# A change to a kernel

A Trainium2 kernel in Tile for eight cores. Each change is traced through the code before it is run; then its result is given, and at the end why.

## The inputs

From the reference program:

~~~python
kernel_name = 'mk_perceiver_d1_seqx_r2_171e0f'
~~~

The reference program's inputs, by name, type and shape, before any split over the cores:

~~~text
x: bfloat16 [16, 64, 512]
ctx_1024: bfloat16 [16, 1601, 512]
L0_xattn_Wq: bfloat16 [512, 512]
L0_xattn_Wk: bfloat16 [512, 512]
L0_xattn_Wv: bfloat16 [512, 512]
L0_xattn_Wp: bfloat16 [512, 512]
L0_xattn_bp: bfloat16 [512]
L0_attn_Wq: bfloat16 [512, 512]
L0_attn_bq: bfloat16 [512]
L0_attn_Wk: bfloat16 [512, 512]
L0_attn_bk: bfloat16 [512]
L0_attn_Wv: bfloat16 [512, 512]
L0_attn_bv: bfloat16 [512]
L0_attn_Wo: bfloat16 [512, 512]
L0_attn_bo: bfloat16 [512]
L0_ffn_W_fc: bfloat16 [2048, 512]
L0_ffn_W_proj: bfloat16 [512, 2048]
~~~

## The kernel

This version passes the check below.

~~~python
from fractions import Fraction
import ml_dtypes
import numpy as np
import concourse.bass as bass
from concourse import mybir
from concourse.kernels.custom_comms.operand import DstId, remote_transfer
from concourse.libnrt import CoreAddress, get_dma_mask_from_physical, logical_to_physical_core_id
from concourse.masks import make_identity
B3 = ("core_a", "core_b", "hbm")
BF = mybir.dt.bfloat16
F32 = mybir.dt.float32
AF = mybir.ActivationFunctionType
OP = mybir.AluOpType
NH, HD, D, NQ, NK, NB = 16, 32, 512, 64, 1601, 2
FF = 2048
EPS = 1e-5
SC = HD ** -0.5
SUM_RANGE = 1e13
def input_shard_spec():
    return {"x": (B3, None, None), "ctx_1024": (B3, None, None)}
def lif_thresholds(beta=Fraction(9, 10), thr=Fraction(1), steps=5):
    pieces = [(None, None, Fraction(0), Fraction(0), 0)]
    for _ in range(steps):
        new = []
        for lo, hi, a, c, n in pieces:
            cuts = [lo]
            if a > 0:
                t = (thr - c) / a
                if (lo is None or t > lo) and (hi is None or t < hi):
                    cuts.append(t)
            cuts.append(hi)
            for l, h in zip(cuts, cuts[1:]):
                fired = (a > 0 and l is not None and a * l + c >= thr) or (a == 0 and c > thr)
                a2, c2 = beta * a + 1, beta * c - (thr if fired else 0)
                t = (thr - c2) / a2
                if (l is None or t > l) and (h is None or t < h):
                    new.append((l, t, a2, c2, n))
                    new.append((t, h, a2, c2, n + 1))
                else:
                    new.append((l, h, a2, c2, n + (l is not None and a2 * l + c2 >= thr)))
        pieces = new
    out = []
    for (_, h, _, _, n), (l, _, _, _, m) in zip(pieces, pieces[1:]):
        assert h == l and m >= n
        out += [float(h)] * (m - n)
    assert len(out) == steps and pieces[0][4] == 0
    return out
def tables():
    bf = ml_dtypes.bfloat16
    bias = -(2.0 ** np.linspace(-4.0, -0.3, NH))[:, None] * np.arange(NQ)[None, :]
    E = np.repeat(np.exp(bias).reshape(2, 2, 4, NQ).transpose(1, 3, 0, 2).reshape(128, 8)[:, :, None], HD, axis=2).astype(bf)
    ind = np.zeros((4, 128), bf)
    ali = np.zeros((4, 4, 2, NQ), bf)
    for half in range(2):
        a = np.stack([np.stack([bias[4 * (2 * gh + half) + r] for gh in range(2)]) for r in range(4)]) / SC
        hi = a.astype(bf)
        ali[half], ali[2 + half] = hi, (a - hi.astype(np.float64)).astype(bf)
        ind[half, half * 64:half * 64 + 64] = ind[2 + half, half * 64:half * 64 + 64] = 1
    sel = np.zeros((128, 2, NQ), bf)
    for r in range(4):
        for gh in range(2):
            sel[32 * r + gh, gh, :] = 1
    return {"E": E, "ind": ind, "ali": ali, "sel": sel}
def kernel(tc, ins, outs):
    nc = tc.nc
    PS = bass.MemoryType.PSUM
    x, ctx = ins["x"], ins["ctx_1024"]
    cf = ctx.rearrange("b s d -> (b s) d")
    xf = x.rearrange("b s d -> (b s) d")
    taus = lif_thresholds()
    consts = tables()
    with (
        tc.tile_pool(name="w", bufs=1) as wp,
        tc.tile_pool(name="work", bufs=1) as wk,
        tc.tile_pool(name="pt", bufs=3) as ptp,
        tc.tile_pool(name="pm", bufs=3, space=PS) as pm,
        tc.tile_pool(name="pa", bufs=1, space=PS) as pa,
    ):
        nc.scalar.preload_act_table_set("natural_log_exp_and_others")
        def wload(name, shape=(128, 4, 512)):
            return wp.tile(list(shape), BF, name=name)
        yT = wload("yT", (128, 4, NB * NK + 14))
        ytail = wload("ytail", (128, 4, 16))
        x_all = wload("x_all", (128, 512))
        x_row = wload("x_row", (128, 2, 512))
        Wk, Wv, Wq, Wp = (wload(n) for n in ("Wk", "Wv", "Wq", "Wp"))
        aq, ak, av, ao = (wload(n) for n in ("aqT", "akT", "avT", "aoT"))
        fc = wload("fcT", (128, 4, FF))
        pj = wload("pjT", (128, 16, 512))
        bor, bvE = wload("bor", (64, 512)), wload("bvE", (128, 8, HD))
        bq, bk = (wload(n, (128, 4)) for n in ("bq", "bk"))
        E, ind, ali, sel = (wload(n, c.shape) for n, c in consts.items())
        def natural(w):
            return w.rearrange("(k p) e -> p k e", p=128)
        def tr(out, in_):
            nc.sync.dma_start_transpose(out=out, in_=in_)
        def ytr(a, b):
            tr(yT[:, :, a:b], cf[a:b, :])
        wk_in = natural(ins["L0_xattn_Wk"])
        nc.scalar.dma_start(out=Wk[:, :, 0:256], in_=wk_in[:, :, 0:256])
        ytr(0, 256)
        nc.scalar.dma_start(out=Wk[:, :, 256:512], in_=wk_in[:, :, 256:512])
        ytr(256, 512)
        nc.scalar.dma_start(out=x_all[:], in_=xf)
        nc.scalar.dma_start(out=Wv[:], in_=natural(ins["L0_xattn_Wv"]))
        ytr(512, 1024)
        nc.scalar.dma_start(out=Wq[:], in_=natural(ins["L0_xattn_Wq"]))
        for a, b in ((1024, 1616), (1616, 2128), (2128, 2640), (2640, 3200)):
            ytr(a, b)
        tr(ytail[:], cf[3186:3202, :])
        nc.gpsimd.tensor_copy(yT[:, :, 3200:3202], ytail[:, :, 14:16])
        nc.sync.dma_start(out=Wp[:], in_=natural(ins["L0_xattn_Wp"]))
        nc.sync.dma_start(out=x_row[0:64], in_=x.rearrange("b s d -> s b d"))
        for b in range(2):
            nc.sync.dma_start(out=x_row[64:128, b, :], in_=ins["L0_xattn_bp"][:].partition_broadcast(64))
        nc.sync.dma_start(out=bor[:], in_=ins["L0_attn_bo"][:].partition_broadcast(64))
        for t, (n, c) in zip((E, ind, ali, sel), consts.items()):
            nc.sync.dma_start(out=t[:], in_=nc.inline_tensor(c, name="tbl_" + n)[:])
        with nc.allow_non_contiguous_dma(reason="small bias columns"):
            for t, n in ((bq, "bq"), (bk, "bk")):
                nc.sync.dma_start(out=t[:], in_=ins["L0_attn_" + n].rearrange("(k p) -> p k", p=128))
        for h in range(2):
            for a in range(2):
                c0 = (2 * a + h) * 128
                nc.sync.dma_start(out=bvE[h * 64:(h + 1) * 64, a * 4:(a + 1) * 4, :],
                                  in_=ins["L0_attn_bv"][c0:c0 + 128].partition_broadcast(64).rearrange("p (r d) -> p r d", r=4))
        nc.gpsimd.tensor_mul(bvE[:], bvE[:], E[:])
        for t, n in ((aq, "Wq"), (ak, "Wk"), (av, "Wv"), (ao, "Wo")):
            tr(t[:], ins["L0_attn_" + n][:, :])
        for i in range(4):
            tr(fc[:, :, i * 512:(i + 1) * 512], ins["L0_ffn_W_fc"][i * 512:(i + 1) * 512, :])
        for i in range(4):
            tr(pj[:, i * 4:(i + 1) * 4, :], ins["L0_ffn_W_proj"][:, i * 512:(i + 1) * 512])
        ident = wload("ident", (128, 128))
        make_identity(nc, ident[:])
        twice = wload("twice", (128, 64))
        for h in range(2):
            nc.gpsimd.tensor_copy(twice[h * 64:(h + 1) * 64, :], ident[h * 64:(h + 1) * 64, h * 64:(h + 1) * 64])
        ones = wload("ones", (128, 32))
        nc.gpsimd.memset(ones[:], 1.0)
        epsc = wp.tile([128, 1], F32, name="epsc")
        nc.gpsimd.memset(epsc[:], EPS)
        negm = wload("negm", (128, 4, 32))
        nc.gpsimd.memset(negm[:], 0.0)
        def mm(shape, dtype=F32, tag="mm"):
            return pm.tile(list(shape), dtype, tag=tag, name=tag)
        turn = [""]
        def wtile(shape, dtype, tag):
            tag = tag + turn[0]
            return wk.tile(list(shape), dtype, tag=tag, name=tag)
        def ln_apply_T(X, mv, n, tag, then=lambda: None):
            rs = wtile([n, 2], F32, "rs")
            nc.scalar.activation(rs[:, 0:1], mv[:, 1:2], AF.Ln, bias=epsc[:n, :])
            nc.scalar.activation(rs[:, 1:2], rs[:, 0:1], AF.Exp, scale=-0.5)
            xn = wtile([n, 512], BF, "xn" + tag)
            shared = turn[0] == "1" and tag == "c"
            if shared:
                nm = wtile([n, 1], F32, "nm")
                nc.vector.tensor_scalar(nm[:], mv[:, 0:1], rs[:, 1:2], -1.0, OP.mult, OP.mult)
                nc.scalar.activation(xn[:, 0:256], X[0], AF.Identity, bias=nm[:], scale=rs[:, 1:2])
            for c in range(int(shared), 2):
                nc.vector.tensor_scalar(xn[:, c * 256:(c + 1) * 256], X[c], mv[:, 0:1], rs[:, 1:2], OP.subtract, OP.mult)
            then()
            yield
            tp = mm([128, 4, n], BF)
            for k in range(4):
                nc.tensor.transpose(tp[:, k, :], xn[:, k * 128:(k + 1) * 128], ident[:n, :n])
            xT = wtile([128, 4, n], BF, "xT" + tag)
            nc.vector.tensor_copy(xT[:], tp[:])
            return xT
        def recip(out, in_, tag):
            l = wtile([128, 256], F32, tag)
            nc.scalar.activation(l[:], in_, AF.Ln)
            nc.scalar.activation(out, l[:], AF.Exp, scale=-1.0)
        KT = wload("KT", (128, 4, NK))
        V = wload("V", (128, 13, 512))
        QT = wload("QT", (128, 4, 128))
        res = [wload("res%d" % b, (128, 256)) for b in range(2)]
        def kproj(b, c):
            k0 = b * NK + c * 512
            k1 = min(k0 + 512, (b + 1) * NK)
            parts = [(k0, k1)] if b or c else [(0, 256), (256, 512)]
            for g2 in ((0, 1), (2, 3)):
                for a, e in parts:
                    for g in g2:
                        p = mm([128, 512])
                        for k in range(4):
                            nc.tensor.matmul(p[:, :e - a], lhsT=Wk[:, k, g * 128:(g + 1) * 128], rhs=yT[:, k, a:e], start=k == 0, stop=k == 3)
                        (nc.scalar.copy if g == 3 else nc.vector.tensor_copy)(KT[:, g, a - b * NK:e - b * NK], p[:, :e - a])
                        yield
        def vproj(b, t):
            k0 = b * NK + t * 128
            n = min(128, (b + 1) * NK - k0)
            p = mm([128, 512])
            for k in range(4):
                nc.tensor.matmul(p[:n, :], lhsT=yT[:, k, k0:k0 + n], rhs=Wv[:, k, :], start=k == 0, stop=k == 3)
            (nc.scalar.copy if t % 2 else nc.vector.tensor_copy)(V[:n, t, :], p[:n, :])
        def scores(b, ts):
            sc = pa.tile([128, 4, 512], F32, tag="sc", name="sc")
            for i, t in enumerate(ts):
                k0 = t * 128
                n = min(128, NK - k0)
                for g in range(4):
                    for r in range(4):
                        nc.tensor.matmul(sc[:n, r, i * 256 + g * 64:i * 256 + g * 64 + 64], lhsT=KT[r * 32:(r + 1) * 32, g, k0:k0 + n],
                                         rhs=QT[r * 32:(r + 1) * 32, g, b * 64:(b + 1) * 64], start=True, stop=True, tile_position=(r * 32, 0))
            n = min(128, NK - ts[0] * 128)
            pt = ptp.tile([128, 4, 512], BF, tag="pt", name="pt")
            w = 256 * len(ts)
            nc.scalar.activation(pt[:n, :, :w], sc[:n, :, :w], AF.Exp, scale=SC)
            if len(ts) == 1:
                return pt, pt
            ps = ptp.tile([128, 4, 256], BF, tag="ps", name="ps")
            nc.vector.tensor_add(ps[:], pt[:, :, 0:256], pt[:, :, 256:512])
            if ts[0] % 4 == 0:
                half.append(ps)
                return pt, None
            return pt, (half.pop(), ps)
        def pv(b, ts, pts, acc):
            pt, ps = pts
            for i, t in enumerate(ts):
                n = min(128, NK - t * 128)
                last = t == 12
                for g in range(4):
                    for r in range(4):
                        h = 4 * g + r
                        nc.tensor.matmul(acc[r * 32:(r + 1) * 32, g * 64:(g + 1) * 64], lhsT=V[:n, t, h * 32:(h + 1) * 32],
                                         rhs=pt[:n, r, i * 256 + g * 64:i * 256 + (g + 1) * 64], start=t == 0 and g == 0, stop=last,
                                         tile_position=(0, r * 32), skip_group_check=True)
            if last:
                owed.append(ps)
            for s in owed:
                m = n if s is ps else 128
                for r in range(4):
                    nc.tensor.matmul(acc[r * 32:(r + 1) * 32, 256:512], lhsT=ones[:m, :], rhs=s[:m, r, 0:256],
                                     start=False, stop=s is ps, tile_position=(0, r * 32), skip_group_check=True)
            owed.clear()
            if ps and t == 11:
                owed.extend(ps)
            elif ps and not last:
                both = ptp.tile([128, 4, 256], BF, tag="ps2", name="ps2")
                nc.vector.tensor_add(both[:], ps[0][:], ps[1][:])
                owed.append(both)
        accs, half, owed, fill, flag_value = {}, [], [], [], []
        bad = wp.tile([128, 1], BF, name="bad")
        nc.gpsimd.memset(bad[:], 0.0)
        flag = wp.tile([1, 1], mybir.dt.int32, name="flag")
        def xattn(b):
            pend = None
            for c in range(7):
                ts = [2 * c, 2 * c + 1] if c < 6 else [12]
                if b == 0 and c < 2:
                    yield from kproj(0, c)
                elif c % 2 == 0 and (b or c > 2):
                    yield from kproj(b, c // 2)
                if b == 0 and c == 0:
                    pro = prologue()
                    for t in range(4):
                        next(pro, None)
                        vproj(b, t)
                elif b or c > 1:
                    for t in ts:
                        vproj(b, t)
                        yield
                pt = scores(b, ts)
                if pend:
                    if b not in accs:
                        accs[b] = pa.tile([128, 512], F32, tag="acc", name="acc")
                    pv(b, *pend, accs[b])
                yield c == 6 or None
                pend = (ts, pt)
            pv(b, *pend, accs[b])
            yield
        def xattn_max(b):
            nm = wtile([64, 4, 32], BF, "nm")
            nc.vector.memset(nm[:], 0.0)
            part = wtile([64, 4], F32, "part")
            for g in range(4):
                for r in range(4):
                    for j in range(4):
                        w = min(512, NK - j * 512)
                        p = mm([64, 512])
                        nc.tensor.matmul(p[:, :w], lhsT=QT[r * 32:(r + 1) * 32, g, b * 64:(b + 1) * 64], rhs=KT[r * 32:(r + 1) * 32, g, j * 512:j * 512 + w],
                                         start=True, stop=True, tile_position=(r * 32, 0))
                        nc.vector.tensor_reduce(part[:, j:j + 1], p[:, :w], mybir.AxisListType.X, OP.max)
                    nc.vector.tensor_reduce(nm[:, r, g:g + 1], part[:], mybir.AxisListType.X, OP.max, negate=True)
            mp = mm([128, 64], BF)
            nc.tensor.transpose(mp[:], nm[:].rearrange("q r c -> q (r c)"), ident[:64, :64])
            mT = wtile([128, 64], BF, "nmT")
            nc.vector.tensor_copy(mT[:], mp[:])
            qb, mb = (wtile([128, 4, 4, 64], BF, n) for n in ("qb", "mb"))
            nc.vector.memset(qb[:], 0.0)
            for r in range(4):
                nc.vector.tensor_copy(qb[r * 32:(r + 1) * 32, :, r, :], QT[r * 32:(r + 1) * 32, :, b * 64:(b + 1) * 64])
            nc.vector.tensor_tensor(mb[:], ident[:].rearrange("p (r c) -> p c r", r=4)[:, 0:4, :].unsqueeze(3).to_broadcast([128, 4, 4, 64]),
                                    mT[:].unsqueeze(1).unsqueeze(1).to_broadcast([128, 4, 4, 64]), OP.mult)
            one = wtile([128, 128], BF, "one")
            nc.vector.memset(one[:], 1.0)
            sums = pa.tile([128, 512], F32, tag="acc", name="acc")
            vals = [mm([128, 2, 256]) for _ in range(2)]
            for c in range(7):
                ts = [2 * c, 2 * c + 1] if c < 6 else [12]
                sc = pa.tile([128, 4, 512], F32, tag="sc", name="sc")
                for i, t in enumerate(ts):
                    n = min(128, NK - t * 128)
                    for g in range(4):
                        out = sc[:n, g, i * 256:(i + 1) * 256]
                        nc.tensor.matmul(out, lhsT=KT[:, g, t * 128:t * 128 + n], rhs=qb[:, g, :, :].rearrange("p r q -> p (r q)"), start=True, stop=False)
                        nc.tensor.matmul(out, lhsT=one[:, :n], rhs=mb[:, g, :, :].rearrange("p r q -> p (r q)"), start=False, stop=True)
                pt = ptp.tile([128, 4, 512], BF, tag="pt", name="pt")
                w = 256 * len(ts)
                nc.scalar.activation(pt[:n, :, :w], sc[:n, :, :w], AF.Exp, scale=SC)
                for i, t in enumerate(ts):
                    for g in range(4):
                        nc.tensor.matmul(vals[g // 2][:, g % 2, :], lhsT=V[:n, t, g * 128:(g + 1) * 128], rhs=pt[:n, g, i * 256:(i + 1) * 256],
                                         start=t == 0 and g % 2 == 0, stop=t == 12, skip_group_check=True)
                    for r in range(4):
                        nc.tensor.matmul(sums[r * 32:(r + 1) * 32, 256:512], lhsT=ones[:n, :], rhs=pt[:n, :, i * 256 + r * 64:i * 256 + (r + 1) * 64],
                                         start=t == 0, stop=t == 12, tile_position=(0, r * 32), skip_group_check=True)
            acc = wtile([128, 512], F32, "accs")
            nc.vector.tensor_copy(acc[:, 256:512], sums[:, 256:512])
            for r in range(4):
                for g in range(4):
                    nc.vector.tensor_copy(acc[r * 32:(r + 1) * 32, g * 64:(g + 1) * 64], vals[g // 2][r * 32:(r + 1) * 32, g % 2, r * 64:(r + 1) * 64])
            accs[b] = acc
        def prologue():
            st = wtile([128, 6], F32, "st")
            nc.vector.bn_stats(st[:], x_all[:])
            mv = wtile([128, 2], F32, "mv")
            nc.vector.bn_aggr(mv[:], st[:])
            xT = yield from ln_apply_T([x_all[:, 0:256], x_all[:, 256:512]], mv, 128, "a")
            yield
            p = mm([128, 4, 128])
            for g in range(4):
                for k in range(4):
                    nc.tensor.matmul(p[:, g, :], lhsT=Wq[:, k, g * 128:(g + 1) * 128], rhs=xT[:, k, :], start=k == 0, stop=k == 3)
            nc.vector.tensor_copy(QT[:], p[:])
            yield
        def two_banks(n, w):
            t = pa.tile([128, 4, 512], F32, tag="sc", name="sc")
            return [t[:n, i, 0:w] for i in range(2)]
        def out_proj(aT, W, add, split, banks=None):
            w = 512 // split
            X = banks or [mm([64, w])[:] for _ in range(split)]
            st = wtile([64, split, 6], F32, "st2")
            for c in range(split):
                nc.tensor.matmul(X[c], lhsT=twice[:], rhs=add[:, c * w:(c + 1) * w], start=True, stop=False)
            yield
            for c in range(split):
                for g in range(4):
                    nc.tensor.matmul(X[c], lhsT=aT[:, g, :], rhs=W[:, g, c * w:(c + 1) * w], start=False, stop=g == 3)
                nc.vector.bn_stats(st[:, c, :], X[c])
            mv = wtile([64, 2], F32, "mv2")
            nc.vector.bn_aggr(mv[:], st[:].rearrange("p a b -> p (a b)"))
            return [X[c * split // 2][:, c * 256 % w:c * 256 % w + 256] for c in range(2)] + X, mv
        def v4(ap):
            return ap.rearrange("p (g q) -> p g q", g=4)
        def tail(b, redo=False):
            acc = accs[b]
            aT = wtile([128, 4, 64], BF, "aT")
            rec = wtile([128, 256], F32, "rec")
            recip(rec[:], acc[:, 256:512], "lns")
            nc.vector.tensor_tensor(aT[:], v4(acc[:, 0:256]), v4(rec[:]), OP.mult)
            if not redo:
                ext = wtile([128, 2], F32, "ext")
                nc.vector.tensor_reduce(ext[:, 0:1], acc[:, 256:512], mybir.AxisListType.X, OP.max)
                nc.vector.tensor_reduce(ext[:, 1:2], acc[:, 256:512], mybir.AxisListType.X, OP.min)
                nc.vector.scalar_tensor_tensor(bad[:], ext[:, 0:1], SUM_RANGE, bad[:], OP.is_gt, OP.add)
                nc.vector.scalar_tensor_tensor(bad[:], ext[:, 1:2], 1.0 / SUM_RANGE, bad[:], OP.is_lt, OP.add)
            x1, mv = yield from out_proj(aT, Wp, x_row[:, b, :], 1, two_banks(64, 512)[:1] if b else None)
            x1s = wtile([64, 512], F32, "x1s")
            xhl = wtile([128, 512], BF, "xhl")
            n1 = yield from ln_apply_T(x1, mv, 64, "b", lambda: (nc.scalar.copy if b else nc.vector.tensor_copy)(x1s[:], x1[2]))
            nc.gpsimd.tensor_add(x1s[:], x1s[:], bor[:])
            nc.gpsimd.tensor_copy(xhl[0:64, :], x1s[:])
            nc.gpsimd.tensor_sub(xhl[64:128, :], x1s[:], xhl[0:64, :])
            yield
            qk = []
            for w, bias, nm in ((aq, bq, "q2"), (ak, bk, "k2")):
                p = mm([128, 4, 64])
                for g in range(4):
                    for k in range(4):
                        nc.tensor.matmul(p[:, g, :], lhsT=w[:, k, g * 128:(g + 1) * 128], rhs=n1[:, k, :], start=k == 0, stop=k == 3)
                t = wtile([128, 4, 64], BF, nm)
                nc.vector.tensor_tensor(t[:], p[:], bias[:].unsqueeze(2).to_broadcast([128, 4, 64]), OP.add)
                qk.append(t)
            yield
            sq = pa.tile([128, 4, 512], F32, tag="sc", name="sc")
            for r in range(4):
                nc.tensor.matmul(sq[:, r, 0:128], lhsT=ind[:], rhs=ali[:, r, :, :], start=True, stop=False, skip_group_check=True)
            for g in range(4):
                for r in range(4):
                    h0 = (g % 2) * 64
                    nc.tensor.matmul(sq[h0:h0 + 64, r, (g // 2) * 64:(g // 2) * 64 + 64], lhsT=qk[0][r * 32:(r + 1) * 32, g, :], rhs=qk[1][r * 32:(r + 1) * 32, g, :],
                                     start=False, stop=True, tile_position=(r * 32, h0), skip_group_check=True)
            nc.vector.tensor_reduce(negm[:, :, 0:2], sq[:, :, 0:128].rearrange("p r (c k) -> p r c k", c=2), mybir.AxisListType.X, OP.max, negate=True)
            p = mm([128, 256])
            for k in range(4):
                for b2 in range(2):
                    nc.tensor.matmul(p[b2 * 64:(b2 + 1) * 64, :], lhsT=n1[:, k, :], rhs=av[:, k, :].rearrange("p (a b e) -> p b a e", a=2, b=2)[:, b2],
                                     start=k == 0, stop=k == 3, tile_position=(0, b2 * 64), skip_group_check=True)
            v2, v2f = wtile([128, 8, HD], BF, "v2"), wtile([128, 8, HD], F32, "v2f")
            nc.vector.tensor_tensor(v2f[:], p[:].rearrange("p (h d) -> p h d", h=8), E[:], OP.mult)
            nc.gpsimd.tensor_add(v2[:], v2f[:], bvE[:])
            yield
            mp = mm([128, 128], BF)
            nc.tensor.transpose(mp[:], negm[:].rearrange("p r c -> p (r c)"), ident[:])
            mT = wtile([128, 128], BF, "mT")
            nc.vector.tensor_copy(mT[:], mp[:])
            if b and not redo:
                nbad = mm([1, 1])
                nc.tensor.matmul(nbad[:], lhsT=bad[:], rhs=ones[:, 0:1], start=True, stop=True)
                nc.vector.tensor_copy(flag[:], nbad[:])
            sc = pa.tile([128, 4, 512], F32, tag="sc", name="sc")
            hs = [(a, b2, r) for a in range(2) for b2 in range(2) for r in range(4)]
            for a, b2, r in hs:
                nc.tensor.matmul(sc[b2 * 64:(b2 + 1) * 64, r, a * 64:(a + 1) * 64], lhsT=qk[1][r * 32:(r + 1) * 32, 2 * a + b2, :], rhs=qk[0][r * 32:(r + 1) * 32, 2 * a + b2, :],
                                 start=a == 0, stop=False, tile_position=(r * 32, b2 * 64), skip_group_check=True)
            yield
            for a, b2, r in hs:
                nc.tensor.matmul(sc[b2 * 64:(b2 + 1) * 64, r, a * 64:(a + 1) * 64], lhsT=sel[r * 32:(r + 1) * 32, a, :], rhs=mT[r * 32:(r + 1) * 32, b2 * 64:(b2 + 1) * 64],
                                 start=False, stop=True, tile_position=(r * 32, b2 * 64), skip_group_check=True)
            p2 = wtile([128, 4, 128], BF, "p2")
            nc.scalar.activation(p2[:], sc[:, :, 0:128], AF.Exp, scale=SC)
            yield
            o = pa.tile([128, 4, 512], F32, tag="sc", name="sc")
            for bank, lhs in ((2, E), (0, v2)):
                for a, b2, r in hs:
                    nc.tensor.matmul(o[r * 32:(r + 1) * 32, bank + b2, a * 64:(a + 1) * 64], lhsT=lhs[b2 * 64:(b2 + 1) * 64, a * 4 + r, :], rhs=p2[b2 * 64:(b2 + 1) * 64, r, a * 64:(a + 1) * 64],
                                     start=True, stop=True, tile_position=(b2 * 64, r * 32), skip_group_check=True)
            oT = wtile([128, 4, 64], BF, "oT")
            rec = wtile([128, 2, 128], F32, "rec2")
            ln2 = wtile([128, 2, 128], F32, "ln2")
            nc.scalar.activation(ln2[:], o[:, 2:4, 0:128], AF.Ln)
            nc.scalar.activation(rec[:], ln2[:], AF.Exp, scale=-1.0)
            nc.vector.tensor_tensor(oT[:].rearrange("p (a b) q -> p b a q", a=2), o[:, 0:2, 0:128].rearrange("p b (a q) -> p b a q", a=2),
                                    rec[:].rearrange("p b (a q) -> p b a q", a=2), OP.mult)
            x2, mv = yield from out_proj(oT, ao, xhl[:], b + 1)
            x5 = wtile([128, 256], F32, "x5")
            for c in range(2):
                nc.scalar.mul(x5[c * 64:(c + 1) * 64, :], x2[c], 5.0)
            n2 = yield from ln_apply_T(x2, mv, 64, "c")
            yield
            hT = wtile([128, 16, 64], BF, "hT")
            ys = []
            def ffn1(f4):
                p = mm([128, 4, 64])
                for f in range(4):
                    ff = f4 * 4 + f
                    for k in range(4):
                        nc.tensor.matmul(p[:, f, :], lhsT=fc[:, k, ff * 128:(ff + 1) * 128], rhs=n2[:, k, :], start=k == 0, stop=k == 3)
                rl = wtile([128, 4, 64], F32, "rl" + "ab"[f4 % 2])
                nc.scalar.activation(rl[:], p[:], AF.Relu)
                nc.vector.tensor_tensor(hT[:, f4 * 4:(f4 + 1) * 4, :], rl[:], p[:], OP.mult)
            w = 128 * (2 - b)
            def ffn2(f4, cs):
                if not ys:
                    ys.extend([two_banks(128, w)[0], pa.tile([128, w], F32, tag="acc", name="acc")[:]] if b else [mm([128, w])[:]])
                for c in cs:
                    for f in range(f4 * 4, f4 * 4 + 4):
                        for hf in range(2):
                            nc.tensor.matmul(ys[c][hf * 64:(hf + 1) * 64, :], lhsT=hT[:, f, :], rhs=pj[:, f, hf * 256 + c * w:hf * 256 + (c + 1) * w],
                                             start=f == 0, stop=f == 15, tile_position=(0, hf * 64), skip_group_check=True)
            def lif(c, ts):
                xs = x5[:, c * w:(c + 1) * w]
                for tau in ts:
                    nc.vector.scalar_tensor_tensor(xs, ys[c], tau, xs, OP.is_gt, OP.add)
            for st in "F0 F1 F2 F3 Y0 Y1a Y2a Y3a Y1b Y2b Y3b".split() if b else "F0 F1 F2 Y0 Y1 Y2 F3 Y3".split():
                f4 = int(st[1])
                if st[0] == "F":
                    ffn1(f4)
                else:
                    ffn2(f4, {"a": (0,), "b": (1,)}.get(st[2:], range(len(ys) or b + 1)))
                if st == "Y3a":
                    lif(0, taus[:3])
                if st not in ("Y3", "Y3b"):
                    yield
            if b == 0:
                lif(0, taus[:2])
                yield
                lif(0, taus[2:4])
                yield
                lif(0, taus[4:])
                nc.scalar.mul(res[b][:], x5[:], 0.2)
            else:
                last = wtile([128, 128], F32, "last")
                lif(1, taus[:1])
                lif(0, taus[3:4])
                lif(1, taus[1:2])
                lif(0, taus[4:])
                nc.scalar.mul(res[b][:, 0:128], x5[:, 0:128], 0.2)
                lif(1, taus[2:3])
                nc.vector.tensor_scalar(last[:], ys[1], taus[4], 0.2, OP.is_gt, OP.mult)
                lif(1, taus[3:4])
                nc.vector.scalar_tensor_tensor(res[b][:, 128:256], x5[:, 128:256], 0.2, last[:], OP.mult, OP.add)
            yield
        warm = wload("warm", (128, 512))
        nc.vector.memset(warm[:], 0.0)
        every = wload("every", (128, 8, 512))
        nc.gpsimd.memset(every[:], 0.0)
        of = outs[0].rearrange("(r b) s (h c) -> h s r b c", b=2, h=2)
        def send(cc, b):
            slot = cc.sems[b]
            cs = slice(b * 256, (b + 1) * 256)
            for arm in tc.SwitchCoreId([mybir.EngineType.Pool], n=128):
                rank = arm.logical % 8
                phys = [logical_to_physical_core_id(arm.logical - rank + r, arm.node_id_4) for r in range(8)]
                if rank == 0:
                    if b == 0:
                        cc.wait_entry_barrier(synchronizes=[every[:, 1:8, :]])
                    n = sum(get_dma_mask_from_physical(p, phys[0]).bit_count() for p in phys[1:])
                    cc.wait_inc(slot, n, acquire=[every[:, 1:8, cs]])
                else:
                    to = CoreAddress.from_physical(phys[0])
                    cc.remote_dma_fused([remote_transfer(
                        dst_ids=[DstId(rid=to.rid, pnc=to.pnc)], dma_engine_mask=get_dma_mask_from_physical(phys[rank], phys[0]),
                        remote_sem=slot.sem, src=res[b][:], dst=every[:, rank, cs])])
        def store_own(b):
            for h in range(2):
                nc.sync.dma_start(out=of[h, :, 0, b, :], in_=res[b][h * 64:(h + 1) * 64, :])
        def store(b):
            for h in range(2):
                nc.sync.dma_start(out=of[h, :, 1:8, b, :], in_=every[h * 64:(h + 1) * 64, 1:8, b * 256:(b + 1) * 256])
        PE = {mybir.EngineType.PE}
        with tc.manual_schedule(engines=PE):
            pw = mm([128, 512])
            for _ in range(8):
                nc.tensor.matmul(pw[:], lhsT=warm[:, 0:128], rhs=warm[:], start=True, stop=True)
            u0, u1 = xattn(0), xattn(1)
            for mark in u0:
                if mark:
                    break
            next(u1)
            next(u0)
            t0, t1 = tail(0), tail(1)
            def step(t, k):
                turn[0] = k
                more = next(t, False) is None
                turn[0] = ""
                return more
            for i, mark in enumerate(u1, 1):
                for _ in range([1, 3, 9, 10, 11, 13, 14, 22, 24, 28].count(i)):
                    step(t0, "0")
                if mark:
                    break
            def play(seq):
                for k in seq:
                    if k in "01":
                        step((t0, t1)[int(k)], k)
                    elif k == "v":
                        flag_value.append(nc.values_load(flag[0:1, 0:1], min_val=0, max_val=512))
                    elif k == "e":
                        next(u1)
                    elif k == "f":
                        fill.append(pa.tile([128, 512], F32, tag="acc", name="acc"))
                        warmup(1)
                    else:
                        warmup(int(k[1:]))
            def warmup(n):
                for i in range(n):
                    nc.tensor.matmul(fill[-1][:, 256:512], lhsT=warm[:, 0:128], rhs=warm[:, 0:256], start=True, stop=True, skip_group_check=True)
        both = PE | {mybir.EngineType.DVE}
        with tc.manual_schedule(engines=both):
            play("0 e 1 0 0 1 f 0 0 0 d3 1 d4 1 0 1 d2 1 1 0 1 0 v d8 1 0 d16".split())
        with tc.collective(replica_groups=[list(range(8))], shared_outs=[every[:, 1:8, :]], sems=2) as cc:
            with tc.If(flag_value[0] < 1) as safe:
                store_own(0)
                send(cc, 0)
                store(0)
                with tc.manual_schedule(engines=both):
                    play(['1', 'f', 'd2', '1', '1', '1', '1'])
                    while step(t1, "1"):
                        pass
                store_own(1)
                send(cc, 1)
                store(1)
            with safe.Else():
                turn[0] = "0"
                for b in (1, 0):
                    if b == 0:
                        for c in range(4):
                            for _ in kproj(0, c):
                                pass
                        for t in range(13):
                            vproj(0, t)
                    xattn_max(b)
                    for _ in tail(b, True):
                        pass
                turn[0] = ""
                for b in range(2):
                    store_own(b)
                    send(cc, b)
                    store(b)
~~~

## The check

Each version is built for the chip and then run in the instruction-level simulator with its race detector on. The run must end, and the outputs must be finite and agree with the reference within bounds. A version can fail by a data race, a semaphore race, a deadlock, NaN or inf, wrong values, a read of memory that it has not written, or a refusal by the build. The simulator fills memory that was never written with NaN and refuses most reads of bytes that still belong to an earlier tile. Tile gives a tile its slot at its first write; tiles of one tag take their slots in the order in which the code first writes them, while other ready work may be reordered; a deadlock over slots is found when the kernel is built.

## Change 1, to the kernel above

~~~diff
--- before.py
+++ after.py
@@ -368,6 +368,7 @@
                 nc.vector.scalar_tensor_tensor(bad[:], ext[:, 0:1], SUM_RANGE, bad[:], OP.is_gt, OP.add)
                 nc.vector.scalar_tensor_tensor(bad[:], ext[:, 1:2], 1.0 / SUM_RANGE, bad[:], OP.is_lt, OP.add)
             x1, mv = yield from out_proj(aT, Wp, x_row[:, b, :], 1, two_banks(64, 512)[:1] if b else None)
+            yield
             x1s = wtile([64, 512], F32, "x1s")
             xhl = wtile([128, 512], BF, "xhl")
             n1 = yield from ln_apply_T(x1, mv, 64, "b", lambda: (nc.scalar.copy if b else nc.vector.tensor_copy)(x1s[:], x1[2]))
@@ -436,7 +437,8 @@
             nc.vector.tensor_tensor(oT[:].rearrange("p (a b) q -> p b a q", a=2), o[:, 0:2, 0:128].rearrange("p b (a q) -> p b a q", a=2),
                                     rec[:].rearrange("p b (a q) -> p b a q", a=2), OP.mult)
             x2, mv = yield from out_proj(oT, ao, xhl[:], b + 1)
-            x5 = wtile([128, 256], F32, "x5")
+            yield
+            x5 = wk.tile([128, 256], F32, tag="rec1", name="x5") if redo else wtile([128, 256], F32, "x5")
             for c in range(2):
                 nc.scalar.mul(x5[c * 64:(c + 1) * 64, :], x2[c], 5.0)
             n2 = yield from ln_apply_T(x2, mv, 64, "c")
@@ -465,7 +467,7 @@
                 xs = x5[:, c * w:(c + 1) * w]
                 for tau in ts:
                     nc.vector.scalar_tensor_tensor(xs, ys[c], tau, xs, OP.is_gt, OP.add)
-            for st in "F0 F1 F2 F3 Y0 Y1a Y2a Y3a Y1b Y2b Y3b".split() if b else "F0 F1 F2 Y0 Y1 Y2 F3 Y3".split():
+            for st in "F0 F1 F2 F3 Y0 Y1a Y2a Y3a Y1b Y2b Y3b".split() if b else "F0 F1 F2 F3 Y0 Y1 Y2 Y3".split():
                 f4 = int(st[1])
                 if st[0] == "F":
                     ffn1(f4)
@@ -476,6 +478,10 @@
                 if st not in ("Y3", "Y3b"):
                     yield
             if b == 0:
+                if not redo:
+                    ysb = wk.tile([128, 256], F32, tag="lns1", name="ysb")
+                    nc.scalar.copy(ysb[:], ys[0])
+                    ys[0] = ysb[:]
                 lif(0, taus[:2])
                 yield
                 lif(0, taus[2:4])
@@ -539,7 +545,7 @@
                 turn[0] = ""
                 return more
             for i, mark in enumerate(u1, 1):
-                for _ in range([1, 3, 9, 10, 11, 13, 14, 22, 24, 28].count(i)):
+                for _ in range([1, 3, 3, 9, 10, 11, 13, 14, 22].count(i)):
                     step(t0, "0")
                 if mark:
                     break
@@ -561,14 +567,16 @@
                     nc.tensor.matmul(fill[-1][:, 256:512], lhsT=warm[:, 0:128], rhs=warm[:, 0:256], start=True, stop=True, skip_group_check=True)
         both = PE | {mybir.EngineType.DVE}
         with tc.manual_schedule(engines=both):
-            play("0 e 1 0 0 1 f 0 0 0 d3 1 d4 1 0 1 d2 1 1 0 1 0 v d8 1 0 d16".split())
+            play("e 1 0 1 0 1 f d9 0 d4 1 0 1 0 1 0 1 1 0 1 0 0 v 1 1 0 0 d6".split())
         with tc.collective(replica_groups=[list(range(8))], shared_outs=[every[:, 1:8, :]], sems=2) as cc:
             with tc.If(flag_value[0] < 1) as safe:
+                with tc.manual_schedule(engines=both):
+                    play("1 0 0 f d2".split())
                 store_own(0)
                 send(cc, 0)
                 store(0)
                 with tc.manual_schedule(engines=both):
-                    play(['1', 'f', 'd2', '1', '1', '1', '1'])
+                    play("1 1 1 1".split())
                     while step(t1, "1"):
                         pass
                 store_own(1)
~~~

### Trace

1. The diff, hunk by hunk.
   - A `yield` between the first `out_proj` and `x1s`: the bank `x1` (tag `mm` for b=0, `sc` for b=1) stays live over one more step.
   - A `yield` after the second `out_proj`: `x2` stays live longer. `x5` takes tag `rec1` when `redo`.
   - The b=0 stage order becomes F0–F3, then Y0–Y3.
   - For b=0 without `redo`, `ys[0]` is copied to SBUF tile `ysb`, tag `lns1`.
   - The step list in the `u1` loop goes from 10 entries to 9.
   - The `play` strings change. Two steps of `t0`, one of `t1` and a fill move into the `If`, before `store_own(0)`.

2. Steps of `tail` now:
   - 1 is `aT` and the start of `out_proj`; 2 its finish; 3 `x1s` and normalisation; 4 transposes to `n1`; 5 `qk`.
   - 6 is `sq` and `v2`; 7 `mT`, flag and the start of `sc`; 8 `p2`; 9 `o` and the start of `out_proj`; 10 its finish.
   - 11 is `x5` and normalisation; 12 `n2`; 13–16 F0–F3; 17–19 Y0–Y2.
   - For b=0, 20 is Y3, `ysb` and two thresholds; 21 two more thresholds; 22 the last threshold and `res[0]`.

3. Is `res[0]` complete before `store_own(0)`? `u1` yields 7+3+7+3+7+3+6 = 36 times, and one is taken by `next(u1)`. So i runs to 35 and all nine entries fire. The first play string holds eleven zeros, making 20, and `"1 0 0 f d2"` adds two. Step 22 writes `res[0]` ahead of `store_own(0)` and `send(cc, 0)`, so the count closes exactly.

4. Is the flag written before it is read? Nine ones come before `v`, and `t1` step 7 holds `nc.vector.tensor_copy(flag[:], nbad[:])`. Both `bad` updates are in step 1 of each tail, earlier still. The order holds.

5. Loop placement: i=1 step 1; i=3 steps 2 and 3; i=9, 10, 11 steps 4, 5, 6; i=13 step 7; i=14 step 8; i=22 step 9.
   - Can the one `sc` slot be asked for twice? `t0` holds it from step 7 to step 8. i=13 is yield 14 of `u1`, the last `kproj` yield of c=2. From there to yield 15 only `vproj` runs, on tag `mm`. `scores` comes at yield 17.
   - Step 9 creates and finishes with `o` before c=4's scores at yield 27.
   - No overlap in the loop.

6. `mm` has three slots. From i=22 `t0` holds one for `x2` (b=0, split 1) until step 11. `kproj` and `vproj` take one at a time and copy it out in the same step, so two remaining slots suffice. The open accumulation group of `x2` has its own 2 KiB bank, so no other `start=True` clears its bits; the Trainium skill's PSUM page limits the clear to the bank containing the output.

7. The play string, with live slots:
   - `e`: the last `pv`. `1`: `t1` step 1 takes `sc` through `two_banks`.
   - `0 1 0 1`: `t0` 10, `t1` 2, `t0` 11, `t1` 3. `t0` allocates no `sc` here, `x2` is released at step 11, and `t1` releases `sc` at step 3.
   - `f d9`: the `acc` slot; its earlier tile was last read in `t1` step 1.
   - `0 d4 1 0 1 0 1 0 1 1 0`: `t0` 12, `t1` 4, F0, `qk`, F1, `sq`, F2, `t1` 7 and 8, F3. Every `mm` tile closes inside its step, and `qk`'s two close one after the other.
   - `1`: `t1` step 9 holds two `mm` slots for split 2. `0`: Y0 takes the third. `0`: Y1 allocates nothing.
   - `v 1 1`: steps 10 and 11 release the two.
   - `0 0`: Y2, Y3 and the copy release the third.
   
   The peak is three of three, and no fourth is requested while they are held. PE and DVE follow code order, and each release depends on earlier code, so no cycle forms.

8. `t0` F3 now runs before Y0. `ffn1` alternates `rla0` and `rlb0`, one slot each: F2 reuses `rla0` after F0's multiply, F3 reuses `rlb0` after F1's. All sixteen `hT` chunks exist before their `ffn2` reads.

9. `ysb`: who writes it and is the shape right? `ys[0]` is `mm([128, 256])[:]`. `nc.scalar.copy(ysb[:], ys[0])` writes all 256 fp32 columns before `lif` reads them. ScalarE may read PSUM. `ffn2` is finished, so replacing the list entry redirects only `lif`. Tag `lns1` was last used in `t1` step 1, whose `rec1` Exp is its final reader. The size is the same, so SBUF does not grow.

10. What is live across the `If`?
   - From `t0`: `x50`, `ysb` and `res[0]`. From `t1`: `x51` and `xnc1`. No PSUM tile of either tail is.
   - Does `Else` ask for a tag whose last use lies in the first arm? `Else` runs with `turn[0] = "0"`, so it would have taken `x50`, which steps 21 and 22 still use in the first arm. The line `tag="rec1"` if `redo` avoids that. `rec1` was last read by `t1`'s `aT` multiply, before the `If`.
   - The other `0` tags (`hT0`, `xTc0`, `rla0`, `mv20`) have their last access by step 20, before the `If`. `lns1` is not requested in `Else`, where `recip` uses `lns0`.
   - `rec1` serves both redo passes in turn; the b=1 pass ends with its `res[1]` reads before b=0 begins.

11. `res[0]` is now first written inside an arm and again in `Else`. It is a `w` tile with its own tag and no competitor for the slot, and each arm writes all 256 columns over 128 partitions before it sends. No read precedes a write.

12. Inside the `If`: `1` is `t1` step 12 with one `mm` tile, then `0 0`, then `f d2`. The new `acc` tile waits for the first fill, whose last matmuls are `d6`. Y0 of `t1` later takes `acc` after `d2` and `sc` after `o`. The remaining `1 1 1 1` and the `while` drain `t1` through its `res[1]` writes before `store_own(1)`. Semaphore lines in `send` are untouched.

13. Shared tiles: `negm` is written and transposed by `t0` in steps 6 and 7 within the loop, long before `t1` step 6. `mv2`, `st2` and `xhl` carry the turn suffix, so the added yields expose none of them to the other tail.

14. Weighing: no step yields a fault. The riskiest new access is `x50` living into one arm of the `If`, with its tag otherwise wanted in the other; the `rec1` choice closes it. Next is the three-of-three `mm` peak, closed by `v 1 1` releasing two slots before any further request. The forecast is that the version passes.

Verdict before the run: it passes the check (chance of passing: 86 in 100).

### Result

The version passed the check.

## Why change 1 passed

A near version deadlocked:

~~~text
concourse.bass_interp.DeadlockException: Deadlock detected!
Tile x50_3305 (needed by I-3306, InstActivation from kernel.py::443) is waiting for a slot of tag 'x50' (without tag= or offset=, a tile's tag is its name) of pool 'work' (bufs=1); all of that tag's slots are held by x50_1791.
If the tiles on a line above must be live at the same time, raise bufs= for their tag or give some of them another tag.
Core 0, ins I-3312, InstTensorScalarPtr from kernel.py::162 deadlocked waiting for instruction I-3306, InstActivation from kernel.py::443 to complete in instruction I-3312
[cut]
~~~

From that version to this one:

~~~diff
--- before.py
+++ after.py
@@ -439,5 +439,5 @@
             x2, mv = yield from out_proj(oT, ao, xhl[:], b + 1)
             yield
-            x5 = wtile([128, 256], F32, "x5")
+            x5 = wk.tile([128, 256], F32, tag="rec1", name="x5") if redo else wtile([128, 256], F32, "x5")
             for c in range(2):
                 nc.scalar.mul(x5[c * 64:(c + 1) * 64, :], x2[c], 5.0)
@@ -468,5 +468,5 @@
                 for tau in ts:
                     nc.vector.scalar_tensor_tensor(xs, ys[c], tau, xs, OP.is_gt, OP.add)
-            for st in "F0 F1 F2 F3 Y0 Y1a Y2a Y3a Y1b Y2b Y3b".split() if b else "F0 F1 F2 Y0 Y1 Y2 F3 Y3".split():
+            for st in "F0 F1 F2 F3 Y0 Y1a Y2a Y3a Y1b Y2b Y3b".split() if b else "F0 F1 F2 F3 Y0 Y1 Y2 Y3".split():
                 f4 = int(st[1])
                 if st[0] == "F":
@@ -479,4 +479,8 @@
                     yield
             if b == 0:
+                if not redo:
+                    ysb = wk.tile([128, 256], F32, tag="lns1", name="ysb")
+                    nc.scalar.copy(ysb[:], ys[0])
+                    ys[0] = ysb[:]
                 lif(0, taus[:2])
                 yield
~~~

Moving the last two steps of `t0` into the `If` is the dangerous part. In the kernel before the change, ten list entries and ten zeros ran all twenty steps of that tail before the `If`, so its `x5` tile was already free. Now nine entries and eleven zeros make twenty of twenty-two steps. The last two, in `play("1 0 0 f d2".split())`, still read `x5` inside the first arm.

`Else` runs with `turn[0] = "0"`, so `wtile([128, 256], F32, "x5")` would ask there for tag `x50` again, while its one slot is held by a tile whose last readers stand in the other arm. The near version did this: `x50_3305`, needed by I-3306 at the `nc.scalar.mul(x5[...])` activation, waits for the slot held by `x50_1791`. The waiting I-3312 is likely the redo tail's normalisation.

Giving the redo tile `tag="rec1"` keeps it right: that slot's last reader is the `aT` multiply of `t1`, before the `If`. The rule comes from the message: a one-slot tag cannot be taken while another tile holds it. That the last readers stood in the other arm is read from the code.

On a chip. No chip run of this version is shown, and a pass in the simulator leaves that open.

The trace in hindsight. The forecast was right, for the right cause. Step 10 decided it by naming `x50` as live into one arm and `rec1` as the way out. Step 1 has one false statement: "one of `t1` and a fill move into the `If`". Both already stood there, in `play(['1', 'f', 'd2', '1', '1', '1', '1'])`; they move ahead of `store_own(0)`, and only the two steps of `t0` enter the arm. Step 3 is loose: 36 is the count of `u1`'s yields up to its mark, and a 37th, after the last `pv`, is the one that `e` takes; i still runs to 35. Step 10 lists `res[0]` among the tiles live across the `If`, but, as step 11 says, it is first written inside an arm. Recounts of 36 yields up to the mark, 9 + 11 + 2 = 22 steps, nine ones before `v` and the three-slot peak of `mm` agree with the code. The pass settles the doubts about slots in steps 5, 6, 7 and 10 for the build.

To carry over. When steps of a split generator move into one arm of an `If`, list the tiles they still use and check that the other arm requests none of the same single-slot tags, with the tag suffix in force there.
